# A change to a kernel

A Trainium2 kernel in Tile. Each change is traced through the code before it is run; then its result is given, and at the end why.

## The kernel

This version passes the check below. Parts that the changes do not touch are left out, as marked.

~~~python
import math
from collections import namedtuple
from contextlib import ExitStack
import concourse.bass as bass
import concourse.tile as tile
from concourse import bass_isa, mybir
from concourse.bass import ds
from concourse.masks import make_identity
F32 = mybir.dt.float32
I32 = mybir.dt.int32
BF16 = mybir.dt.bfloat16
AF = mybir.ActivationFunctionType
ALU = mybir.AluOpType
AX = mybir.AxisListType
PSUM = bass.MemoryType.PSUM
DRAM = bass.MemoryType.DRAM
P = 125
D = 256
# ... lines 19 to 22 left out
        self.tc, self.nc, self.N, self.E = tc, tc.nc, n, e
        self.NT = n // P
        assert self.NT * P == n
        self.groups = [(g, min(4, self.NT - g)) for g in range(0, self.NT, 4)]
        self.T = -(-e // 1024) * 8
        nc = self.nc
        self.ident = cpool.tile([128, 128], F32, name="ident")
        make_identity(nc, self.ident)
        self.ones_row = cpool.tile([1, 128], F32, name="ones_row")
        nc.vector.memset(self.ones_row, 1.0)
        self.ones_col = cpool.tile([128, 1], F32, name="ones_col")
# ... lines 34 to 36 left out
        self.bd = cpool.tile([128, 128], F32, name="bd")
# ... lines 38 to 40 left out
def pools(k, stack, sbuf=(), psum=()):
    out = []
    for name, bufs in sbuf:
        out.append(stack.enter_context(k.tc.tile_pool(name=name, bufs=bufs)))
    for name, bufs in psum:
        out.append(stack.enter_context(k.tc.tile_pool(name=name, bufs=bufs, space=PSUM)))
    return out
def load_w(k, pool, w, name):
    kk, m = w.shape
    t = pool.tile([128, kk // 128, m], F32, name=name, tag=name)
    k.nc.sync.dma_start(t, w.rearrange("(c p) m -> p c m", p=128))
    return t
def load_col(k, pool, b, name):
    m = b.shape[0]
    t = pool.tile([128, m // 128], F32, name=name, tag=name)
    k.nc.sync.dma_start(t, b.rearrange("(c p) -> p c", p=128))
    return t
def load_row(k, pool, b, name):
    m = b.shape[0]
    t = pool.tile([1, m], F32, name=name, tag=name)
    k.nc.sync.dma_start(t, b.rearrange("(a m) -> a m", a=1))
    return t
# ... lines 63 to 66 left out
    st = pool.tile([P, k.NT, 6], F32, name="ln_st", tag="ln_st")
# ... lines 68 to 79 left out
def ln_to_T(k, pool, pp, src, dstT, g=None, b=None, keep=None):
    nc = k.nc
    mv, rs = ln_stats(k, pool, src)
    for g0, ng in k.groups:
# ... lines 84 to 106 left out
        nc.tensor.matmul(ps, lhs(c), w(c), start=(c == 0), stop=(bias is None and c == n_chunks - 1))
# ... lines 108 to 111 left out
    nj = w1.shape[2] // 128
    for g0, ng in k.groups:
# ... lines 114 to 134 left out
        row = pp.tile([128, 512], F32, name="row", tag="row")
# ... lines 136 to 147 left out
    nc, N, T, E = k.nc, k.N, k.T, k.E
# ... lines 149 to 152 left out
    mult = keep.tile([128, T], F32, name="mult")
    spot = keep.tile([128, T], I32, name="spot")
    with ExitStack() as st:
        p1, wp, pp = pools(k, st, [("edge", 1), ("edge_w", 3)], [("edge_ps", 4)])
# ... lines 157 to 222 left out
    for ix, row in zip(index, rows):
# ... lines 224 to 230 left out
def after(k, ins, others):
    for other in others:
        k.tc.add_manual_dep(
            ins.ins, other.ins.name,
            mybir.DependencyInfo(mybir.DependencyClass.Sync, mybir.DependencyReason.DATA),
            reason="rows of the table",
        )
def l0_mix(k, x, a, y_out):
    nc, N, NT = k.nc, k.N, k.NT
    scale = 32.0 ** -0.25
    with ExitStack() as st:
        big, wts, wp, hp, pp, cx = pools(
            k, st, [("m_big", 1), ("m_w", 2), ("m_work", 2), ("m_hid", 2)], [("m_ps", 2), ("m_cx", 1)]
        )
        y = big.tile([P, NT, D], F32, name="y")
        for g0, ng in k.groups:
            nc.sync.dma_start(y[:, g0 : g0 + ng], tok(x)[:, g0 : g0 + ng])
        hT = big.tile([128, 2, N], F32, name="hT")
        kT = big.tile([128, 2, N], F32, name="kT")
# ... lines 250 to 349 left out
        for g0, ng in k.groups:
            nc.sync.dma_start(tok(y_out)[:, g0 : g0 + ng], y[:, g0 : g0 + ng])
def l0_conv(k, hT, counts, a, n):
    nc, N, NT = k.nc, k.N, k.NT
    with ExitStack() as st:
        big, wts = pools(k, st, [("c_big", 1), ("c_w", 1)])
        qT = big.tile([128, 2, N], F32, name="qT")
        kT = big.tile([128, 2, N], F32, name="kT")
# ... lines 358 to 425 left out
                        mx = wp.tile([P, 8], F32, name="mx", tag="mx")
# ... lines 427 to 459 left out
                        dg = wp.tile([P, P], F32, name="dg", tag="dg")
# ... lines 461 to 486 left out
    nc, NT = k.nc, k.NT
# ... lines 488 to 530 left out
SLOTS = [
    64, 44, 42, 40, 40, 38, 38, 36, 36, 36, 34, 34, 34, 32, 32, 32, 32, 30, 30, 30, 28, 28, 26, 26, 22
]
SUB = 8
Order = namedtuple("Order", "perm near base some slots bias fill")
def gather(k, out, table, index):
    return k.nc.gpsimd.indirect_dma_start(
        out=out, out_offset=None, in_=table,
        in_offset=bass.IndirectOffsetOnAxis(ap=index, axis=0),
    )
def node_order(k, dram, src, dst, keep, tmp, pp, over):
    nc, N, NT, T, E = k.nc, k.N, k.NT, k.T, k.E
    total = sum(SLOTS)
    NQ, NB = len(SLOTS), max(SLOTS)
# ... lines 545 to 547 left out
    base = keep.tile([128, NQ], I32, name="base")
    some = keep.tile([128, NQ], F32, name="some")
    slots = keep.tile([128, total], I32, name="slots")
    bias = keep.tile([128, total], F32, name="bias")
    lo = keep.tile([128, NQ], F32, name="lo")
    hi = keep.tile([128, NQ], F32, name="hi")
    at = keep.tile([128, NB], F32, name="at")
# ... lines 555 to 557 left out
    one, wp = tmp
    sd = one.tile([128, T + 1], I32, name="sd")
    nc.vector.memset(sd, N)
    rows = dst[0 : full * T].rearrange("(p t) -> p t", t=T)
# ... lines 562 to 565 left out
    last = dst[full * T : E].rearrange("(p t) -> p t", p=1)
# ... lines 567 to 571 left out
    ps = pp.tile([128, 512], F32, name="cps", tag="cps")
    nc.tensor.transpose(ps[:, :128], sf[:, 0:1].to_broadcast([128, 128]), k.ident)
    heads = one.tile([128, 128], F32, name="heads")
# ... lines 575 to 579 left out
    row = one.tile([P, NT], F32, name="row")
# ... lines 581 to 589 left out
    first = one.tile([P, NT], F32, name="first")
# ... lines 591 to 600 left out
    nc.vector.scalar_tensor_tensor(first, row, float(T), first, op0=ALU.mult, op1=ALU.add)
# ... lines 602 to 608 left out
    ps = pp.tile([128, 512], F32, name="cps", tag="cps")
# ... lines 610 to 615 left out
    nc.gpsimd.iota(
        at, pattern=[[1, NB]], base=0, channel_multiplier=0, allow_small_or_imprecise_dtypes=True
# ... lines 618 to 621 left out
        cls.unsqueeze(2).to_broadcast([P, NT, NB]), op=ALU.is_equal,
# ... lines 623 to 629 left out
    before = one.tile([P, NT + 1, NB], F32, name="before")
# ... lines 631 to 636 left out
        ps = pp.tile([128, 512], F32, name="cps", tag="cps")
# ... lines 638 to 643 left out
        ps = pp.tile([128, 512], F32, name="cps", tag="cps")
# ... lines 645 to 649 left out
    sums = [one.tile([P, NB], F32, name=f"sums{b}") for b in range(2)]
# ... lines 651 to 660 left out
        pos, pos, sums[b].unsqueeze(1).to_broadcast([P, NT, NB]), op=ALU.add
# ... lines 662 to 687 left out
    pl = one.tile([128, NQ, 4], F32, name="pl")
# ... lines 689 to 697 left out
    more = one.tile([128, NQ], F32, name="more")
    nc.vector.tensor_tensor(more, pl[:, :, 2], caps, op=ALU.is_gt)
    nc.vector.tensor_reduce(over[:, 1:2], more, axis=AX.X, op=ALU.max)
    nc.vector.tensor_scalar(some, pl[:, :, 2], 0.5, None, op0=ALU.is_gt)
    src1 = src.rearrange("(e one) -> e one", one=1)
    def fill(i):
        o, s = sum(SLOTS[:i]), SLOTS[i]
        gather(k, slots[:, o : o + s], src1, base[:, i : i + 1])
        b = bias[:, o : o + s]
        nc.vector.tensor_scalar(b, at[:, :s], lo[:, i : i + 1], None, op0=ALU.is_ge)
        nc.vector.scalar_tensor_tensor(
            b, at[:, :s], hi[:, i : i + 1], b, op0=ALU.is_lt, op1=ALU.mult
        )
        nc.vector.tensor_scalar(b, b, BIG, -BIG, op0=ALU.mult, op1=ALU.add)
    return Order(perm, near, base, some, slots, bias, fill)
def steps(ns):
    n = -(-ns // SUB)
    subs = [2 * (ns // 2 // n + (i < ns // 2 % n)) for i in range(n)]
    return [subs[i : i + 2] for i in range(0, n, 2)]
def by_slots(k, order, tabs, heads, scale, pl, edge=None, fill=None):
    nc = k.nc
    qtab, kvtab, gout = tabs
    gp, wp, po, ptag, pq = pl
    wide = 2 * SUB * heads
    d = D // heads
# ... lines 723 to 741 stand in the diff
        s0 = 0
        for c, subs in enumerate(st):
            S = sum(subs)
# ... lines 745 to 757 stand in the diff
                )
                nc.vector.tensor_reduce(
                    al[:, b0 : b0 + m], hv(kv[:, :m, :D]), axis=AX.X, op=ALU.add
                )
                bufs.append((b0, m, kv))
                b0 += m
            a2 = al[:, :S]
            ah = a2.rearrange("p s h -> p h s")
            nc.vector.tensor_tensor(
                a2, a2, order.bias[:, o + s0 : o + s0 + S].unsqueeze(2).to_broadcast([128, S, heads]),
                op=ALU.add,
            )
            nc.vector.tensor_reduce(mx[:, c], ah, axis=AX.X, op=ALU.max)
# ... lines 771 to 778 stand in the diff
            )
            acc = po.tile([128, 512], F32, name=ptag, tag=ptag)
            for b0, m, kv in bufs:
                v = hv(kv[:, :m, D:])
                nc.vector.tensor_tensor(
                    v, v, w3[:, b0 : b0 + m].unsqueeze(3).to_broadcast([128, m, heads, d]),
                    op=ALU.mult,
                )
                for j in range(m):
                    nc.tensor.matmul(
                        acc[:, :D], k.ident, kv[:, j, D:], start=(b0 + j == 0), stop=(b0 + j == S - 1)
                    )
            nc.scalar.copy(res[:, c], acc[:, :D])
            s0 += S
        top = wp.tile([128, heads], F32, name="top", tag="top")
        nc.vector.tensor_reduce(
            top, mx[:, :nC].rearrange("p c h -> p h c"), axis=AX.X, op=ALU.max
        )
        nc.vector.tensor_tensor(
            mx[:, :nC], mx[:, :nC], top.unsqueeze(1).to_broadcast([128, nC, heads]), op=ALU.subtract
        )
        nc.scalar.activation(mx[:, :nC], mx[:, :nC], AF.Exp, scale=scale)
        nc.vector.tensor_tensor(den[:, :nC], den[:, :nC], mx[:, :nC], op=ALU.mult)
        nc.vector.tensor_reduce(
            top, den[:, :nC].rearrange("p c h -> p h c"), axis=AX.X, op=ALU.add
# ... lines 804 to 810 stand in the diff
        r = hv(res[:, :nC])
        nc.vector.tensor_tensor(
            r, r, share.unsqueeze(3).to_broadcast([128, nC, heads, d]), op=ALU.mult
        )
        ps = po.tile([128, 512], F32, name=ptag, tag=ptag)
        for c in range(nC):
            nc.tensor.matmul(ps[:, :D], k.ident, res[:, c], start=(c == 0), stop=(c == nC - 1))
        o1 = wp.tile([128, D], F32, name="o1", tag="o1")
        nc.scalar.copy(o1, ps[:, :D])
        ins = nc.gpsimd.indirect_dma_start(
            out=gout, out_offset=bass.IndirectOffsetOnAxis(ap=order.perm[:, i : i + 1], axis=0),
            in_=o1, in_offset=None,
        )
        for other in sent:
            k.tc.declare_no_dep(ins.ins, other.ins, reason="rows of their own")
        sent.append(ins)
        o += ns
    return sent
def edge_tables(k, dram, n):
    return (
        dram.tile([k.N, D], F32, name=f"qtab{n}"),
        dram.tile([k.N, 2 * D], F32, name=f"kvtab{n}"),
        dram.tile([len(SLOTS) * 128, D], F32, name=f"gout{n}"),
# ... lines 834 to 844 left out
    for lo, m, tab in ((0, 2 * D, tabs[1]), (2 * D, D, tabs[0]), (3 * D, D, sktab)):
        for g0, ng in k.groups:
# ... lines 847 to 859 left out
def l0_conv_join(k, pw, wp, pp, hT, gout, sent, sktab, a, n):
    nc, N, NT = k.nc, k.N, k.NT
# ... lines 862 to 865 left out
    for g0, ng in k.groups:
# ... lines 867 to 872 left out
        for c in range(2):
            ch = slice(c * 128, c * 128 + 128)
# ... lines 875 to 892 left out
    for g0, ng in k.groups:
# ... lines 894 to 897 left out
def l0_gnn_slots(k, dram, order_of, a, y, pp, pq, fin):
    nc, N = k.nc, k.N
    pl = lambda st, *x: pools(k, st, x)
    for n in (1, 2):
        tabs = edge_tables(k, dram, n)
        sktab = dram.tile([N, D], F32, name=f"sktab{n}")
        with ExitStack() as st:
            big, pw, wp = pl(st, ("c_hT", 1), ("c_pw", 1), ("c_st", 1))
            hT = big.tile([128, 2, N], F32, name="hT")
            if n == 1:
                tmp = pl(st, ("n_one", 1), ("n_wk", 4))
                order = order_of(tmp, pp)
# ... lines 910 to 928 left out
    big, pw, wp = pl(fin, ("c_hT", 1), ("c_pw", 1), ("c_st", 2))
# ... lines 930 to 932 left out
def l0_mix_groups(k, dram, a, y, wts, one, wp, hp, pp):
    nc, N, NT = k.nc, k.N, k.NT
    scale = 32.0 ** -0.25
    NG = len(k.groups)
    ps_tile = lambda: pp.tile([128, 512], F32, name="mm", tag="mm")
    def norm_T(g0, ng, g, b):
        st = wp.tile([P, 4, 6], F32, name="ln_st", tag="ln_st")
# ... lines 940 to 956 left out
        for c in range(2):
# ... lines 958 to 962 left out
            nc.scalar.activation(
                hT[:, c, : ng * P], ps[:, : ng * P], AF.Identity,
                bias=b[:, c : c + 1], scale=g[:, c : c + 1],
# ... lines 966 to 969 left out
    for l in range(4):
        g1 = load_col(k, wts, a["ln1_g"][l], "g1")
# ... lines 972 to 988 left out
        for gi, (g0, ng) in enumerate(k.groups):
            w_ = ng * P
            hT = norm_T(g0, ng, g1, e1)
            kT = hp.tile([128, 2, 4 * P], F32, name="kT", tag="kT")
# ... lines 993 to 1042 left out
            qT = hp.tile([128, 2, 4 * P], F32, name="qT", tag="qT")
# ... lines 1044 to 1077 left out
        for gi, (g0, ng) in enumerate(k.groups):
            w_ = ng * P
            qT = hp.tile([128, 2, 4 * P], F32, name="qT", tag="qT")
# ... lines 1081 to 1106 left out
    nc, NT = k.nc, k.NT
    sub = lambda pre: {s[len(pre) :]: v for s, v in a.items() if s.startswith(pre)}
    with ExitStack() as st:
        wts, one, mwp, hp, pp, cp, pq = pools(
            k, st, [("m_w", 1), ("m_one", 1), ("m_work", 1), ("m_hid", 1)],
            [("m_ps", 4), ("c_ps", 2), ("c_qa", 2)],
        )
        for g0, ng in k.groups:
# ... lines 1115 to 1120 left out
        order, hT, wp = l0_gnn_slots(k, dram, order_of, sub("L0_gnn_"), y, cp, pq, st)
        l0_mix_groups(k, dram, sub("L0_mix_"), y, wts, one, mwp, hp, pp)
        for g0, ng in k.groups:
# ... lines 1124 to 1136 left out
    nc, NT, NE = k.nc, k.NT, 16
# ... lines 1138 to 1143 left out
    mx = [one.tile([P, NT], F32, name=f"mx{r}") for r in range(2)]
    at = one.tile([P, NT], F32, name="at")
    for r in range(2):
        nc.vector.tensor_reduce(mx[r], lg, axis=AX.X, op=ALU.max)
# ... lines 1148 to 1151 left out
        nc.vector.tensor_reduce(at, oh[r], axis=AX.X, op=ALU.min)
# ... lines 1153 to 1157 left out
    nc.vector.tensor_tensor(mx[1], mx[1], mx[0], op=ALU.subtract)
# ... lines 1159 to 1161 left out
    nc.vector.tensor_tensor(mx[1], mx[1], mx[0], op=ALU.mult)
    return oh, mx
def gate_logits(k, pp, one, xT, a):
    nc, NT, NE = k.nc, k.NT, 16
# ... lines 1166 to 1169 left out
        ps = pp.tile([128, 512], F32, name="o", tag="o")
# ... lines 1171 to 1175 left out
CAP = 512
def l0_ffn_routed(k, dram, xcur, a, over):
    nc, N, NT = k.nc, k.N, k.NT
    NE = 16
    ns = CAP // 128
# ... lines 1181 to 1183 left out
        big, one, wts, wp, hp, pp = pools(
            k, st, [("f_big", 1), ("f_one", 1), ("f_w", 3), ("f_wk", 3), ("f_hid", 2)], [("f_ps", 2)]
        )
# ... lines 1187 to 1192 left out
        xT = big.tile([128, 2, N], F32, name="xT")
        ln_to_T(k, wp, pp, xcur, xT, keep=acc)
        lg = gate_logits(k, pp, one, xT, a)
        oh, mx = top2(k, one, lg)
# ... lines 1197 to 1202 left out
        sel = one.tile([P, NT, NE], F32, name="sel")
        nc.vector.tensor_tensor(sel, oh[0], oh[1], op=ALU.add)
# ... lines 1205 to 1209 left out
        base = one.tile([P, NT + 1, NE], F32, name="base")
# ... lines 1211 to 1291 left out
    nc, NT = k.nc, k.NT
# ... lines 1293 to 1302 left out
def l0_ffn(k, xcur, a):
    nc, N, NT = k.nc, k.N, k.NT
    NE = 16
    with ExitStack() as st:
        big, one, wts, wp, hp, pp = pools(
            k, st, [("f_big", 1), ("f_one", 1), ("f_w", 2), ("f_wk", 2), ("f_hid", 2)], [("f_ps", 2)]
        )
        acc = big.tile([P, NT, D], F32, name="acc")
        xT = big.tile([128, 2, N], F32, name="xT")
        ln_to_T(k, wp, pp, xcur, xT, keep=acc)
# ... lines 1313 to 1317 left out
        oh, mx = top2(k, one, lg)
# ... lines 1319 to 1342 left out
    nc, tc, N, T = k.nc, k.tc, k.N, k.T
    amax = dram.tile([N + 128, 8], F32, name="amax")
    with ExitStack() as st:
        one, wp, pp = pools(k, st, [("s_one", 1), ("s_wk", 2)], [("s_ps", 2)])
# ... lines 1347 to 1364 left out
            row = pp.tile([128, 512], F32, name="row", tag="row")
# ... lines 1366 to 1400 left out
def l1_gnn(k, dram, xT, xcur, idx, dstc_d, edge_attr, a):
# ... lines 1402 to 1408 left out
    with ExitStack() as st:
# ... lines 1410 to 1415 left out
        weT = one.tile([64, D], F32, name="weT")
        nc.sync.dma_start(weT, a["We"])
        with ExitStack() as s2:
# ... lines 1419 to 1434 left out
            for g0, ng in k.groups:
                sq = wp.tile([P, 4, D], F32, name="sq", tag="sq")
# ... lines 1437 to 1455 left out
        with ExitStack() as s2:
            ep, gp, wp, pp = pools(
                k, s2, [("e_ea", 3), ("e_g", 4), ("e_wk", 3)], [("e_ps", 2)]
            )
            for t0 in range(0, T, 8):
                ea = ep.tile([128, 8, 64], F32, name="ea", tag="ea")
# ... lines 1462 to 1475 left out
                eaT = wp.tile([64, 8, 128], F32, name="eaT", tag="eaT")
# ... lines 1477 to 1485 left out
                for u2 in range(4):
                    t = t0 + 2 * u2
                    kv = gp.tile([128, 2, 2, D], F32, name="kv", tag="kv")
# ... lines 1489 to 1569 left out
        with ExitStack() as s2:
            (wp,) = pools(k, s2, [("r_wk", 2)])
            for i in range(NT):
# ... lines 1573 to 1581 left out
                nc.vector.reciprocal(den, den)
                num = parts[:, 0, :D].rearrange("p (h d) -> p h d", d=32)
                nc.vector.tensor_tensor(
                    num, num, den.unsqueeze(2).to_broadcast([P, 8, 32]), op=ALU.mult
                )
                nc.vector.tensor_tensor(xcur[:, i], xcur[:, i], parts[:, 0, :D], op=ALU.add)
def l1_gnn_slots(k, dram, xT, xcur, order, edge_attr, a):
    nc, N = k.nc, k.N
    tabs = edge_tables(k, dram, 3)
    qtab, kvtab, gout = tabs
    with ExitStack() as st:
        (one,) = pools(k, st, [("e_one", 1)])
        weT = one.tile([128, D], F32, name="weT")
        for b in range(2):
            nc.sync.dma_start(weT[b * 64 : b * 64 + 64], a["We"])
        with ExitStack() as s2:
            pw, wp, pp = pools(k, s2, [("e_pw", 1), ("e_st", 2)], [("e_pps", 4)])
            w4 = pw.tile([128, 2, 4 * D], F32, name="w4")
            b4 = pw.tile([P, 3 * D], F32, name="b4")
            bs = load_row(k, pw, a["bskip"], "bs")
            for j, nm in enumerate(("k", "v", "q", "skip")):
                nc.sync.dma_start(
                    w4[:, :, j * D : j * D + D], a["W" + nm].rearrange("(c p) m -> p c m", p=128)
                )
                if j < 3:
                    nc.sync.dma_start(b4[:, j * D : j * D + D], a["b" + nm].partition_broadcast(P))
            for lo, m, tab in ((0, 2 * D, kvtab), (2 * D, D, qtab), (3 * D, D, None)):
                for g0, ng in k.groups:
                    t = wp.tile([P, 4, m], F32, name=f"st{m}", tag=f"st{m}")
                    for j in range(ng):
                        i = g0 + j
                        ps = pp.tile([128, 512], F32, name="mm", tag="mm")
                        row_matmul(
                            k, ps[:P, :m], lambda c: xT[:, c, i * P : i * P + P],
                            lambda c: w4[:, c, lo : lo + m], bs if tab is None else None, 2,
                        )
                        if tab is None:
                            nc.vector.tensor_tensor(xcur[:, i], ps[:P, :m], xcur[:, i], op=ALU.add)
                        else:
                            nc.vector.tensor_tensor(t[:, j], ps[:P, :m], b4[:, lo : lo + m], op=ALU.add)
                    if tab is not None:
                        nc.sync.dma_start(tok(tab)[:, g0 : g0 + ng], t[:, :ng])
        with ExitStack() as s2:
# ... lines 1625 to 1659 stand in the diff
                part = wp.tile([P, 4, D], F32, name="part", tag="part")
                ld = nc.sync.dma_start(part[:, :ng], tok(gout[0:N, :])[:, g0 : g0 + ng])
                after(k, ld, sent)
# ... lines 1663 to 1668 stand in the diff
    nm = wp.tile([P, 8], F32, name="un_nm", tag="un_nm")
    xs = wp.tile([P, 8, 32], F32, name="un_xs", tag="un_xs")
    nc.scalar.activation(xs[:, :n], x, AF.Copy, scale=scale)
    nc.vector.tensor_tensor(sq[:, :n], xs[:, :n], xs[:, :n], op=ALU.mult)
    nc.vector.tensor_reduce(nm[:, :n], sq[:, :n], axis=AX.X, op=ALU.add)
    nc.scalar.activation(nm[:, :n], nm[:, :n], AF.Sqrt)
    nc.vector.tensor_scalar_max(nm[:, :n], nm[:, :n], 1e-12)
    nc.vector.reciprocal(nm[:, :n], nm[:, :n])
    if isinstance(factor, float):
        nc.vector.tensor_scalar_mul(nm[:, :n], nm[:, :n], factor)
    else:
        nc.vector.tensor_tensor(nm[:, :n], nm[:, :n], factor, op=ALU.mult)
    nc.vector.tensor_tensor(
        w, xs[:, :n], nm[:, :n].unsqueeze(2).to_broadcast([P, n, 32]), op=ALU.mult
    )
def l1_mix(k, xT, xcur, a):
    nc, NT, N = k.nc, k.NT, k.N
    s = 32.0 ** 0.25
    W = 11 * 33
    with ExitStack() as st:
        one, wp = pools(k, st, [("q_one", 1), ("q_wk", 2)])
        wqkv = load_w(k, one, a["Wqkv"], "wqkv")
        bqkv = load_row(k, one, a["bqkv"], "bqkv")
        wpr = load_w(k, one, a["Wproj"], "wpr")
        bpr = load_row(k, one, a["bproj"], "bpr")
        temp = one.tile([P, 8], F32, name="temp")
        nc.sync.dma_start(temp, a["temperature"].rearrange("a h b c -> (a h b c)").partition_broadcast(P))
        nc.vector.tensor_scalar_mul(temp, temp, s)
        m2 = [one.tile([128, 3, W], F32, name=f"m2_{c}") for c in range(2)]
        m1 = [one.tile([128, 4, 33], F32, name=f"m1_{c}") for c in range(2)]
        m0 = one.tile([1, 8, 33], F32, name="m0")
# ... lines 1700 to 1703 left out
        with ExitStack() as s2:
            op, pp, pa = pools(k, s2, [("q_op", 2)], [("q_ps", 2), ("q_acc", 1)])
            for c in range(2):
                kvm = [pa.tile([128, 512], F32, name=f"kvm{b}", tag=f"kvm{b}") for b in range(3)]
                lin = pa.tile([128, 512], F32, name="lin", tag="lin")
                vsm = pa.tile([1, 512], F32, name="vsm", tag="vsm")
                for i in range(NT):
                    first, last = i == 0, i == NT - 1
                    ps = pp.tile([128, 2, 128], F32, name="mm", tag="mm")
                    for kv in range(2):
                        lo = D * (1 + kv) + c * 128
# ... lines 1715 to 1726 left out
                    for h in range(4):
# ... lines 1728 to 1732 left out
                        for b in range(3):
                            nc.tensor.matmul(
# ... lines 1735 to 1737 left out
                                tile_position=(0, h * 32),
# ... lines 1739 to 1750 left out
                nc.scalar.activation(
                    m0[:, c * 4 : c * 4 + 4].rearrange("p h e -> p (h e)"), vsm[:, :132], AF.Copy,
                    scale=s ** 4 / N,
                )
        with ExitStack() as s2:
            op, pp, pq = pools(k, s2, [("q_op2", 2)], [("q_ps2", 2), ("q_psq", 2)])
            for i in range(NT):
# ... lines 1758 to 1774 left out
                qT = wp.tile([128, 2, P], F32, name="qT", tag="qT")
                nc.scalar.copy(qT.rearrange("p c n -> p (c n)"), tp[:, : 2 * P])
                y = wp.tile([P, 8, 33], F32, name="y", tag="y")
                lin = pp.tile([128, 512], F32, name="mm", tag="mm")
# ... lines 1779 to 1789 left out
                for h in range(8):
                    c, hh = h // 4, h % 4
                    rows = slice(hh * 32, hh * 32 + 32)
                    r = pq.tile([P, 3, 512], F32, name="r", tag="r")
                    for b in range(3):
                        nc.tensor.matmul(
                            r[:, b, :W], qT[rows, c], m2[c][rows, b], start=True, stop=True,
                            tile_position=(hh * 32, 0),
                        )
                    pr = op.tile([P, 33, 33], F32, name="pr", tag="pr")
                    nc.vector.tensor_tensor(
                        pr.rearrange("p (b i) e -> p b i e", b=3),
                        r[:, :, :W].rearrange("p b (i e) -> p b i e", e=33),
                        qn[:, h].rearrange("p (b i) -> p b i", b=3).unsqueeze(3).to_broadcast(
# ... lines 1804 to 1810 left out
                y2 = y.rearrange("p h e -> p (h e)")
                nc.vector.tensor_tensor(y2, lin[:P, :264], y2, op=ALU.add)
                rn = wp.tile([P, 8, 1], F32, name="rn", tag="rn")
                nc.vector.reciprocal(rn, y[:, :, 0:1])
                z = wp.tile([P, 8, 32], F32, name="z", tag="z")
                nc.vector.tensor_tensor(z, y[:, :, 1:], rn.to_broadcast([P, 8, 32]), op=ALU.mult)
                tp = pp.tile([128, 512], F32, name="mm", tag="mm")
                for c in range(2):
                    nc.tensor.transpose(
                        tp[:, c * P : c * P + P],
                        z[:, c * 4 : c * 4 + 4].rearrange("p h d -> p (h d)"), k.ident[:P, :P],
                    )
                zT = wp.tile([128, 2, P], F32, name="zT", tag="zT")
                nc.scalar.copy(zT.rearrange("p c n -> p (c n)"), tp[:, : 2 * P])
# ... lines 1825 to 1830 stand in the diff
    kk = kk - 1 if kk > 1 else 1
    wrow = dram.tile([1, N], F32, name="wrow")
    with ExitStack() as st:
        big, one, wp, hp, pp = pools(
# ... lines 1835 to 1837 left out
        xT = big.tile([128, 2, N], F32, name="xT")
        w1 = load_w(k, one, a["w1"], "w1")
        w2 = load_w(k, one, a["w2"], "w2")
        b1 = load_col(k, one, a["b1"], "b1")
        b2 = load_row(k, one, a["b2"], "b2")
        wr = load_w(k, one, a["wr"], "wr")
        br = load_row(k, one, a["br"], "br")
        ln_to_T(k, wp, pp, xcur, xT, keep=xl)
# ... lines 1846 to 1848 left out
        for g0, ng in k.groups:
            cols = slice(g0 * P, (g0 + ng) * P)
# ... lines 1851 to 1870 left out
        for i in range(NT):
            wi = w[:, i : i + 1]
            spans = [(0, i * P, ALU.is_ge, ones), (i * P, N, ALU.is_gt, ones)]
            for b, (lo, hi, op, m) in enumerate(spans):
                if lo < hi:
                    nc.vector.scalar_tensor_tensor(
                        junk[:, lo:hi], all_w[:, lo:hi], wi, m[:, lo:hi], op0=op, op1=ALU.mult,
                        accum_out=cnt[:, i, b : b + 1],
                    )
            dgs = slice(i * P, i * P + P)
# ... lines 1881 to 1886 left out
        nc.vector.scalar_tensor_tensor(w, rank, kk - 0.5, w, op0=ALU.is_lt, op1=ALU.mult)
        def add(i, ps):
            nc.vector.scalar_tensor_tensor(
                xcur[:, i], ps, w[:, i : i + 1], xcur[:, i], op0=ALU.mult, op1=ALU.add
# ... lines 1891 to 1897 stand in the diff
        xT = big.tile([128, 2, k.N], F32, name="xT1")
# ... lines 1899 to 1907 stand in the diff
    sub = lambda pre: {s[len(pre) :]: v for s, v in a.items() if s.startswith(pre)}
    with ExitStack() as st:
        y_mix = dram.tile([k.N, D], F32, name="y_mix")
        with k.tc.tile_pool(name="spots", bufs=1) as keep:
            counts, idx, dstc = edge_prep(k, dram, keep, a["src"], a["dst"])
            l0_mix(k, a["x"], sub("L0_mix_"), y_mix)
        (xpool,) = pools(k, st, [("xcur", 1)])
        xcur = xpool.tile([P, k.NT, D], F32, name="xcur")
        conv = lambda hT, l: l0_conv(k, hT, counts, sub("L0_gnn_"), l)
        l0_gnn(k, a["x"], conv, y_mix, xcur)
        l0_ffn(k, xcur, sub("L0_ffn_"))
        layer1(
            k, dram, a, out, xcur,
            lambda xT, x, w: l1_gnn(k, dram, xT, x, idx, dstc, a["edge_attr_64"], w),
            lambda *_: None,
        )
def fast(k, dram, a, out, over, dump):
    sub = lambda pre: {s[len(pre) :]: v for s, v in a.items() if s.startswith(pre)}
    def show(name, xcur):
        if dump is not None and name in dump:
            k.nc.sync.dma_start(tok(dump[name]), xcur)
    with ExitStack() as st:
        keep, xpool = pools(k, st, [("order", 1), ("xcur", 1)])
        xcur = xpool.tile([P, k.NT, D], F32, name="xcur")
        order_of = lambda tmp, pp: node_order(
            k, dram, a["src"], a["dst"], keep, tmp, pp, over[:, 0:2]
        )
        order = layer0(k, dram, a["x"], order_of, a, xcur)
# ... lines 1936 to 1945 stand in the diff
    with ExitStack() as st:
        cpool = st.enter_context(tc.tile_pool(name="const", bufs=1))
        k = Ctx(tc, n, e, cpool)
        over = cpool.tile([128, 3], F32, name="over")
        nc.vector.memset(over, 0.0)
        with tc.tile_pool(name="scratch", bufs=1, space=DRAM) as dram:
# ... lines 1952 to 1956 left out
        flag = cpool.tile([128, 1], I32, name="flag")
        nc.vector.tensor_copy(flag, top)
        cond = nc.values_load(flag[0:1, 0:1], min_val=0, max_val=1)
        with tc.If(cond > 0):
            with tc.tile_pool(name="scratch_g", bufs=1, space=DRAM) as dram:
                general(k, dram, a, out)
_SKIP = ["L1_ffn_attention_mask"]
_TURN = ["We", "Wq", "Wk", "Wv", "Wskip", "Wqkv", "Wproj"]
# ... lines 1965 to 1990 left out
~~~

## The check

Each version is built for the chip and then run in the instruction-level simulator with its race detector on. The run must end, and the outputs must be finite and agree with the reference within bounds. A version can fail by a data race, a semaphore race, a deadlock, NaN or inf, wrong values, a read of memory that it has not written, or a refusal by the build. The simulator fills memory that was never written with NaN and refuses most reads of bytes that still belong to an earlier tile. Tile gives a tile its slot at its first write; tiles of one tag take their slots in the order in which the code first writes them, while other ready work may be reordered; a deadlock over slots is found when the kernel is built.

## Change 1, to the kernel above

~~~diff
--- before.py
+++ after.py
@@ -723,19 +723,22 @@
     hv = lambda t: t.rearrange("p s (h d) -> p s h d", d=d)
     sent = []
     o = 0
+    if edge is not None:
+        qq = pq.tile([128, 2, D], F32, name="qa", tag="qa")
     for i, ns in enumerate(SLOTS):
         st = steps(ns)
         nC = len(st)
         for t in range(3 * (i == 0) or 1) if fill is not None else ():
             if i + 2 * (i > 0) + t < len(SLOTS):
                 fill(i + 2 * (i > 0) + t)
-        qa = pq.tile([128, 512], F32, name="qa", tag="qa")
         q1 = wp.tile([128, D], F32, name="q1", tag="q1")
         gather(k, q1, qtab, order.near[:, i : i + 1])
-        q = qa[:, :D]
+        if edge is None:
+            qa = pq.tile([128, 512], F32, name="qa", tag="qa")
+            q = qa[:, :D]
+        else:
+            q = qq[:, i % 2]
         nc.scalar.copy(q, q1)
-        if edge is not None:
-            add_edges = edge(i, ns)
         mx = wp.tile([128, 4, heads], F32, name="mx", tag="mx")
         den = wp.tile([128, 4, heads], F32, name="den", tag="den")
         res = wp.tile([128, 4, D], F32, name="res", tag="res")
@@ -745,13 +748,15 @@
             al = wp.tile([128, 2 * SUB, heads], F32, name="al", tag="al")
             bufs = []
             b0 = 0
+            if edge is not None:
+                add_edges = edge(i, s0, S)
             for m in subs:
                 kv = gp.tile([128, SUB, 2 * D], F32, name="kv", tag="kv")
                 for j in range(m):
                     at = o + s0 + b0 + j
                     gather(k, kv[:, j], kvtab, order.slots[:, at : at + 1])
                 if edge is not None:
-                    add_edges(kv, s0 + b0, m)
+                    add_edges(kv, b0, m)
                 nc.vector.tensor_tensor(
                     kv[:, :m, :D], kv[:, :m, :D], q.unsqueeze(1).to_broadcast([128, m, D]),
                     op=ALU.mult,
@@ -771,8 +776,11 @@
             nc.vector.tensor_tensor(
                 a2, a2, mx[:, c].unsqueeze(1).to_broadcast([128, S, heads]), op=ALU.subtract
             )
-            lo = D + c * wide % D
-            w3 = qa[:, lo : lo + S * heads].rearrange("p (s h) -> p s h", h=heads)
+            if edge is None:
+                lo = D + c * wide % D
+                w3 = qa[:, lo : lo + S * heads].rearrange("p (s h) -> p s h", h=heads)
+            else:
+                w3 = a2
             nc.scalar.activation(w3, a2, AF.Exp, scale=scale)
             nc.vector.tensor_reduce(
                 den[:, c], w3.rearrange("p s h -> p h s"), axis=AX.X, op=ALU.add
@@ -804,7 +812,10 @@
         )
         nc.vector.reciprocal(top, top)
         nc.vector.tensor_scalar(top, top, order.some[:, i : i + 1], None, op0=ALU.mult)
-        share = qa[:, : nC * heads].rearrange("p (c h) -> p c h", h=heads)
+        if edge is None:
+            share = qa[:, : nC * heads].rearrange("p (c h) -> p c h", h=heads)
+        else:
+            share = mx[:, :nC]
         nc.vector.tensor_tensor(
             share, mx[:, :nC], top.unsqueeze(1).to_broadcast([128, nC, heads]), op=ALU.mult
         )
@@ -1625,35 +1636,34 @@
             ep, kp, gp, wp, pe, po, pq = pools(
                 k, s2,
                 [("e_ea", 2), ("e_k", 2), ("e_g", 4), ("e_wk", 2)],
-                [("e_pe", 2), ("e_po", 2), ("e_qa", 2)],
-            )
-            def edge(i, ns):
-                ea = ep.tile([128, max(SLOTS) * 64], F32, name="ea", tag="ea")
-                gather(k, ea[:, : ns * 64], edge_attr, order.base[:, i : i + 1])
-                def add_edges(kv, s0, m):
-                    for s1 in range(0, m, 4):
-                        nj = min(4, m - s1) // 2
-                        e = pe.tile([128, 2, 2, D], F32, name="e", tag="e")
-                        for j in range(nj):
-                            c0 = (s0 + s1 + 2 * j) * 64
-                            nc.tensor.transpose(e[:, 0, j, :128], ea[:, c0 : c0 + 128], k.ident)
-                        eaT = kp.tile([128, 2, 128], F32, name="eaT", tag="eaT")
-                        nc.scalar.copy(eaT[:, :nj], e[:, 0, :nj, :128])
-                        for j in range(nj):
-                            for b in range(2):
-                                half = slice(b * 64, b * 64 + 64)
-                                nc.tensor.matmul(
-                                    e[:, b, j], eaT[half, j], weT[half], start=True, stop=True
-                                )
-                        for lo in (0, D):
-                            t = kv[:, s1 : s1 + 2 * nj, lo : lo + D].rearrange(
-                                "p (j b) d -> p b j d", b=2
-                            )
-                            nc.vector.tensor_tensor(t, t, e[:, :, :nj], op=ALU.add)
+                [("e_pe", 2), ("e_po", 1), ("e_qa", 1)],
+            )
+            def edge(i, s0, S):
+                ea = ep.tile([128, 2 * SUB * 64], F32, name="ea", tag="ea")
+                at = order.base[:, i : i + 1]
+                if s0:
+                    at = wp.tile([128, 1], I32, name="eat", tag="eat")
+                    nc.vector.tensor_scalar(at, order.base[:, i : i + 1], s0, None, op0=ALU.add)
+                gather(k, ea[:, : S * 64], edge_attr, at)
+                def add_edges(kv, b0, m):
+                    for j in range(0, m, 2):
+                        c0 = (b0 + j) * 64
+                        e = pe.tile([128, 2, D], F32, name="e", tag="e")
+                        nc.tensor.transpose(e[:, 0, :128], ea[:, c0 : c0 + 128], k.ident)
+                        eaT = kp.tile([128, 128], F32, name="eaT", tag="eaT")
+                        nc.scalar.copy(eaT, e[:, 0, :128])
+                        for b in range(2):
+                            half = slice(b * 64, b * 64 + 64)
+                            nc.tensor.matmul(e[:, b], eaT[half], weT[half], start=True, stop=True)
+                        t = kv[:, j : j + 2].rearrange("p s (t d) -> p s t d", d=D)
+                        nc.vector.tensor_tensor(
+                            t, t, e.unsqueeze(2).to_broadcast([128, 2, 2, D]), op=ALU.add
+                        )
                 return add_edges
             sent = by_slots(
                 k, order, tabs, 8, 1.0 / math.sqrt(32.0), (gp, wp, po, "acc", pq), edge
             )
+    def finish():
         with ExitStack() as s2:
             (wp,) = pools(k, s2, [("r_wk", 2)])
             for g0, ng in k.groups:
@@ -1663,6 +1673,7 @@
                 nc.vector.tensor_tensor(
                     xcur[:, g0 : g0 + ng], xcur[:, g0 : g0 + ng], part[:, :ng], op=ALU.add
                 )
+    return finish
 def unit(k, wp, x, n, w, scale, factor):
     nc = k.nc
     sq = wp.tile([P, 8, 32], F32, name="un_sq", tag="un_sq")
@@ -1825,6 +1836,225 @@
                 po = pp.tile([128, 512], F32, name="mm", tag="mm")
                 row_matmul(k, po[:P, :D], lambda ci: zT[:, ci], lambda ci: wpr[:, ci, :], bpr, 2)
                 nc.vector.tensor_tensor(xcur[:, i], po[:P, :D], xcur[:, i], op=ALU.add)
+def pair_tables(k, one, pp):
+    nc = k.nc
+    i2 = one.tile([128, 64], F32, name="i2")
+    for b in range(4):
+        r = slice(b * 32, b * 32 + 32)
+        for t in range(2):
+            nc.vector.tensor_copy(i2[r, t * 32 : t * 32 + 32], k.ident[r, r])
+    sel = one.tile([128, 496], F32, name="sel")
+    for d in range(1, 17):
+        w = 32 if d < 16 else 16
+        nc.vector.tensor_tensor(
+            sel[:, (d - 1) * 32 : (d - 1) * 32 + w], i2[:, :w], i2[:, d : d + w], op=ALU.add
+        )
+    neg = one.tile([128, 496], F32, name="neg")
+    nc.scalar.mul(neg, sel, -1.0)
+    selT = one.tile([128, 4, 32], F32, name="selT")
+    ps = pp.tile([128, 512], F32, name="w", tag="w")
+    for t in range(4):
+        f = min(128, 496 - t * 128)
+        nc.tensor.transpose(
+            ps[:f, t * 32 : t * 32 + 32], sel[0:32, t * 128 : t * 128 + f], k.ident[:32, :32]
+        )
+        nc.scalar.copy(selT[:f, t], ps[:f, t * 32 : t * 32 + 32])
+    return sel, neg, selT
+def l1_mix_pools(k, st):
+    return pools(
+        k, st, [("q_one", 1), ("q_wk", 2), ("q_x", 1), ("q_sq", 4)], [("q_ps", 2), ("q_a", 1), ("q_b", 1)]
+    )
+def l1_mix_pairs(k, xT, xcur, a, pl):
+    nc, NT, N = k.nc, k.NT, k.N
+    s = 32.0 ** 0.25
+    one, wp, xp, sp, pp, pa, pb = pl
+    ps_tile = lambda: pp.tile([128, 512], F32, name="w", tag="w")
+    wqkv = load_w(k, one, a["Wqkv"], "wqkv")
+    bcol = load_col(k, one, a["bqkv"], "bcol")
+    bv = one.tile([P, D], F32, name="bv")
+    nc.sync.dma_start(bv, a["bqkv"][2 * D : 3 * D].partition_broadcast(P))
+    wpr = load_w(k, one, a["Wproj"], "wpr")
+    bpr = load_row(k, one, a["bproj"], "bpr")
+    temp = one.tile([128, 2], F32, name="temp")
+    t8 = a["temperature"].rearrange("a h b c -> (a h b c)")
+    for h in range(8):
+        r = slice(h % 4 * 32, h % 4 * 32 + 32)
+        nc.scalar.dma_start(temp[r, h // 4 : h // 4 + 1], t8[h : h + 1].partition_broadcast(32))
+    nc.vector.tensor_scalar_mul(temp, temp, s)
+    nc.vector.tensor_scalar_mul(bcol[:, 0:2], bcol[:, 0:2], s)
+    sel, neg, selT = pair_tables(k, one, pp)
+    def unit_T(ch, g0, ng, scale, factor):
+        w_ = ng * P
+        ps = ps_tile()
+        for ci in range(2):
+            nc.tensor.matmul(
+                ps[:, :w_], wqkv[:, ci, ch * 128 : ch * 128 + 128],
+                xT[:, ci, g0 * P : g0 * P + w_], start=(ci == 0), stop=(ci == 1),
+            )
+        x = wp.tile([128, 4 * P], F32, name="x", tag="x")
+        nc.scalar.activation(
+            x[:, :w_], ps[:, :w_], AF.Identity, bias=bcol[:, ch : ch + 1], scale=scale
+        )
+        sq = sp.tile([128, 4 * P], F32, name="sq", tag="sq")
+        nc.scalar.activation(sq[:, :w_], x[:, :w_], AF.Square)
+        ps = ps_tile()
+        nc.tensor.matmul(ps[:, :w_], k.bd, sq[:, :w_], start=True, stop=True)
+        r = xp.tile([128, 4 * P], F32, name="r", tag="r")
+        nc.scalar.activation(r[:, :w_], ps[:, :w_], AF.Sqrt)
+        nc.vector.tensor_scalar_max(r[:, :w_], r[:, :w_], 1e-12)
+        nc.vector.reciprocal(r[:, :w_], r[:, :w_])
+        nc.vector.scalar_tensor_tensor(
+            x[:, :w_], x[:, :w_], factor, r[:, :w_], op0=ALU.mult, op1=ALU.mult
+        )
+        return x
+    for c in range(2):
+        pairs = pa.tile([128, 512], F32, name="pairs", tag="pairs")
+        mom = pb.tile([128, 512], F32, name="mom", tag="mom")
+        for g0, ng in k.groups:
+            kT = unit_T(2 + c, g0, ng, 1.0, s)
+            for j in range(ng):
+                i = g0 + j
+                first, last = i == 0, i == NT - 1
+                tk = slice(j * P, j * P + P)
+                ps = ps_tile()
+                for ci in range(2):
+                    nc.tensor.matmul(
+                        ps[:P, :128], xT[:, ci, i * P : i * P + P],
+                        wqkv[:, ci, 2 * D + c * 128 : 2 * D + c * 128 + 128],
+                        start=(ci == 0), stop=(ci == 1),
+                    )
+                kv = wp.tile([P, 257], F32, name="kvt", tag="kvt")
+                k2 = wp.tile([P, 128], F32, name="k2", tag="k2")
+                v = kv[:, 128:256]
+                nc.vector.memset(kv[:, 256:], 1.0)
+                nc.vector.tensor_tensor(v, ps[:P, :128], bv[:, c * 128 : c * 128 + 128], op=ALU.add)
+                ps = ps_tile()
+                nc.tensor.transpose(ps[:P, :128], kT[:, tk], k.ident)
+                nc.scalar.copy(kv[:, :128], ps[:P, :128])
+                nc.scalar.activation(k2, ps[:P, :128], AF.Square)
+                m0 = nc.tensor.matmul(
+                    mom[:, :257], kv[:, :128], kv, start=first, stop=last, skip_group_check=True
+                )
+                m1 = nc.tensor.matmul(
+                    mom[:, 257:385], k2, v, start=False, stop=last, skip_group_check=True
+                )
+                m2 = nc.tensor.matmul(
+                    mom[:, 385:386], v, k.ones_col[:P], start=False, stop=last, skip_group_check=True
+                )
+                if first:
+                    after(k, m1, [m0])
+                    after(k, m2, [m0])
+                for h in range(4):
+                    rows = slice(h * 32, h * 32 + 32)
+                    ps = ps_tile()
+                    nc.tensor.matmul(
+                        ps[:P, :496], kT[rows, tk], sel[rows], start=True, stop=True,
+                        tile_position=(h * 32, 0),
+                    )
+                    sq = sp.tile([128, 4 * P], F32, name="sq", tag="sq")
+                    nc.scalar.activation(sq[:P, :496], ps[:P, :496], AF.Square)
+                    nc.tensor.matmul(
+                        pairs[rows, :496], v[:, rows], sq[:P, :496], start=first, stop=last,
+                        skip_group_check=True, tile_position=(0, h * 32),
+                    )
+        pm = xp.tile([128, 496], F32, name="pm", tag="pm")
+        nc.scalar.copy(pm, pairs[:, :496])
+        gs = xp.tile([128, 128], F32, name="gs", tag="gs")
+        nc.vector.scalar_tensor_tensor(gs, mom[:, :128], 0.5 / N, k.bd, op0=ALU.mult, op1=ALU.mult)
+        lin = xp.tile([128, 128], F32, name="lin", tag="lin")
+        nc.vector.scalar_tensor_tensor(
+            lin, mom[:, 128:256], s * s / N, k.bd, op0=ALU.mult, op1=ALU.mult
+        )
+        kc = xp.tile([128, 1], F32, name="kc", tag="kc")
+        nc.vector.tensor_scalar_mul(kc, mom[:, 256:257], s * s / N)
+        rd = xp.tile([128, 128], F32, name="rd", tag="rd")
+        nc.vector.tensor_copy(rd, mom[:, 257:385])
+        vc = xp.tile([128, 1], F32, name="vc", tag="vc")
+        nc.vector.tensor_scalar_mul(vc, mom[:, 385:386], s ** 4 / N)
+        wf = xp.tile([128, 4, 128], F32, name="wf", tag="wf")
+        for t in range(4):
+            f = min(128, 496 - t * 128)
+            fs = slice(t * 128, t * 128 + f)
+            ps = ps_tile()
+            m0 = nc.tensor.matmul(
+                ps[:f, :128], pm[:, fs], k.ident, start=True, stop=False, skip_group_check=True
+            )
+            for h in range(4):
+                rows = slice(h * 32, h * 32 + 32)
+                m1 = nc.tensor.matmul(
+                    ps[:f, rows], neg[rows, fs], rd[rows, rows], start=False, stop=True,
+                    skip_group_check=True, tile_position=(h * 32, 0),
+                )
+                after(k, m1, [m0])
+            nc.scalar.activation(wf[:f, t], ps[:f, :128], AF.Copy, scale=0.25 / N)
+        ps = ps_tile()
+        for h in range(4):
+            rows = slice(h * 32, h * 32 + 32)
+            for t in range(4):
+                f = min(128, 496 - t * 128)
+                nc.tensor.matmul(
+                    ps[rows, rows], selT[:f, t], wf[:f, t, rows], start=(t == 0), stop=(t == 3),
+                    skip_group_check=True, tile_position=(0, h * 32),
+                )
+        dg = xp.tile([128, 128], F32, name="dg", tag="dg")
+        nc.vector.memset(dg, 0.0)
+        for h in range(4):
+            rows = slice(h * 32, h * 32 + 32)
+            nc.vector.scalar_tensor_tensor(
+                dg[rows, rows], rd[rows, rows], 0.5 / N, ps[rows, rows],
+                op0=ALU.mult, op1=ALU.subtract,
+            )
+        for g0, ng in k.groups:
+            w_ = ng * P
+            qT = unit_T(c, g0, ng, s, temp[:, c : c + 1])
+            ps = ps_tile()
+            nc.tensor.matmul(ps[:, :w_], gs, qT[:, :w_], start=True, stop=True)
+            u = wp.tile([128, 4 * P], F32, name="u", tag="u")
+            nc.vector.scalar_tensor_tensor(
+                u[:, :w_], ps[:, :w_], kc, qT[:, :w_], op0=ALU.add, op1=ALU.mult
+            )
+            ps = ps_tile()
+            nc.tensor.matmul(ps[:, :w_], k.bd, u[:, :w_], start=True, stop=True)
+            nc.vector.tensor_scalar_add(u[:, :w_], ps[:, :w_], s ** 4)
+            nc.vector.reciprocal(u[:, :w_], u[:, :w_])
+            q2 = sp.tile([128, 4 * P], F32, name="sq", tag="sq")
+            nc.scalar.activation(q2[:, :w_], qT[:, :w_], AF.Square)
+            y = pa.tile([128, 512], F32, name="pairs", tag="pairs")
+            y0 = nc.tensor.matmul(
+                y[:, :w_], lin, qT[:, :w_], start=True, stop=False, skip_group_check=True
+            )
+            y1 = nc.tensor.matmul(
+                y[:, :w_], dg, q2[:, :w_], start=False, stop=False, skip_group_check=True
+            )
+            after(k, y1, [y0])
+            for t in range(4):
+                f = min(128, 496 - t * 128)
+                for h in range(4):
+                    rows = slice(h * 32, h * 32 + 32)
+                    ps = ps_tile()
+                    nc.tensor.matmul(
+                        ps[:f, :w_], sel[rows, t * 128 : t * 128 + f], qT[rows, :w_],
+                        start=True, stop=True, tile_position=(h * 32, 0),
+                    )
+                    sq = sp.tile([128, 4 * P], F32, name="sq", tag="sq")
+                    nc.scalar.activation(sq[:f, :w_], ps[:f, :w_], AF.Square)
+                    y2 = nc.tensor.matmul(
+                        y[rows, :w_], wf[:f, t, rows], sq[:f, :w_], start=False, stop=(t == 3),
+                        skip_group_check=True, tile_position=(0, h * 32),
+                    )
+                    after(k, y2, [y1])
+            z = wp.tile([128, 4 * P], F32, name="z", tag="z")
+            nc.vector.scalar_tensor_tensor(
+                z[:, :w_], y[:, :w_], vc, u[:, :w_], op0=ALU.add, op1=ALU.mult
+            )
+            for j in range(ng):
+                ps = ps_tile()
+                nc.tensor.matmul(
+                    ps[:P, :D], z[:, j * P : j * P + P], wpr[:, c], start=True, stop=(c == 1)
+                )
+                if c == 0:
+                    nc.tensor.matmul(ps[:P, :D], k.ones_row[:, :P], bpr, start=False, stop=True)
+                nc.vector.tensor_tensor(xcur[:, g0 + j], ps[:P, :D], xcur[:, g0 + j], op=ALU.add)
 def l1_ffn(k, dram, xcur, a, out):
     nc, NT, N = k.nc, k.NT, k.N
     kk = max(1, int(0.5 * N))
@@ -1891,7 +2121,7 @@
             )
             nc.sync.dma_start(tok(out)[:, i], xcur[:, i])
         mlp(k, hp, pp, xT, w1, b1, w2, b2, AF.Gelu_apprx_tanh, add)
-def layer1(k, dram, a, out, xcur, gnn, show):
+def layer1(k, dram, a, out, xcur, order, show):
     sub = lambda pre: {s[len(pre) :]: v for s, v in a.items() if s.startswith(pre)}
     with ExitStack() as s2:
         (big,) = pools(k, s2, [("l1_xT", 1)])
@@ -1899,9 +2129,15 @@
         with ExitStack() as s3:
             wp, pp = pools(k, s3, [("l1_w", 2)], [("l1_ps", 2)])
             ln_to_T(k, wp, pp, xcur, xT)
-        gnn(xT, xcur, sub("L1_gnn_"))
-        show("g1", xcur)
-        l1_mix(k, xT, xcur, sub("L1_mix_"))
+        if isinstance(order, Order):
+            with ExitStack() as s3:
+                pl = l1_mix_pools(k, s3)
+                finish = l1_gnn_slots(k, dram, xT, xcur, order, a["edge_attr_64"], sub("L1_gnn_"))
+                l1_mix_pairs(k, xT, xcur, sub("L1_mix_"), pl)
+            finish()
+        else:
+            order(xT, xcur, sub("L1_gnn_"))
+            l1_mix(k, xT, xcur, sub("L1_mix_"))
     show("x3", xcur)
     l1_ffn(k, dram, xcur, sub("L1_ffn_"), out)
 def general(k, dram, a, out):
@@ -1936,10 +2172,7 @@
         show("x1", xcur)
         l0_ffn_routed(k, dram, xcur, sub("L0_ffn_"), over[:, 2:3])
         show("x2", xcur)
-        layer1(
-            k, dram, a, out, xcur,
-            lambda xT, x, w: l1_gnn_slots(k, dram, xT, x, order, a["edge_attr_64"], w), show,
-        )
+        layer1(k, dram, a, out, xcur, order, show)
 def gps_kernel(tc, a, out, dump=None):
     n, e = a["x"].shape[0], a["src"].shape[0]
     nc = tc.nc
~~~

### Trace

1. Hunks in order.
- `by_slots` head: on the edge path `q` becomes half `i % 2` of one PSUM tile `qq` [128, 2, D] from `pq`; `qa` stays for the path without edges.
- `edge(i, s0, S)` is called once per step, with slot offsets `b0` local to the step.
- `w3 = a2` and `share = mx[:, :nC]` on the edge path: in place, SBUF.
- `l1_gnn_slots`: PSUM pools `e_pe` 2, `e_po` 1, `e_qa` 1; smaller `ea`; new index tile `eat`; `e` becomes [128, 2, D]; `add_edges` is rewritten.
- The `gout` read-back moves into `finish()`.
- New `pair_tables`, `l1_mix_pools` (PSUM `q_ps` 2, `q_a` 1, `q_b` 1) and `l1_mix_pairs`.
- `layer1` and `fast`: mix pools open around `l1_gnn_slots`, and `finish()` runs afterwards.

2. PSUM space. A bank is 2048 bytes per partition. Mix: `w` 2 banks, `pairs` 1 (tag shared with `y`), `mom` 1, total 4. With `e_pps` 4 the total is 8. With the edge pools: `e` is 2·256·4 = 2048 bytes, 2 slots; `acc` 1; `qq` 2048 bytes, 1; total 4 + 4 = 8. Both phases fit exactly. `l1_ps` has closed with its `s3` block.

3. SBUF space: can the mix pools live beside the edge pools? Per partition, with NT = 25, N = 3125 (25 entries in `SLOTS`; inferred, N is not printed): `xcur` 25600, `xT` 25000, `slots` and `bias` 870·4·2 = 6960. `e_g` 4·16384 = 65536, `e_ea` 8192, `e_k` 1024, `e_wk` about 2·(1024+4096+1024+512+300) ≈ 14000, `weT` 1024. Mix: `q_one` about 6144+1024+2048+1024+256+3968+512 ≈ 15000; `q_wk` 2·(2000+1028+512+2000+2000) ≈ 15100; `q_x` ≈ 7600; `q_sq` 8000. The sum is about 193 KB against roughly 208 KiB = 213 KB usable. The gap exceeds 5 KiB, so space does not refuse the build on the printed pools.

4. Indices on the edge path. `steps(64)`: n = 8, eight subs of 8, four steps of S = 16, s0 = 0, 16, 32, 48. `steps(44)`: n = 6, 22 // 6 = 3 remainder 4, subs 8, 8, 8, 8, 6, 6. `steps(22)`: subs 8, 8, 6, steps [8, 8] and [6]. Every m is even and S ≤ 16, so `ea[:, : S * 64]` fits 1024 columns; the last `c0` = 14·64 = 896 ends at 1024. The gather starts at row `base + s0` and spans S rows, the same rows as the old s0 + b0 + j offsets, and it ends at `base + ns` as before. `eat` is written by `tensor_scalar` directly before the gather; edge indices below 2^24 stay exact in the fp32 ALU.

5. In-place work. `activation(w3, a2, AF.Exp)` has identical input and output patterns. `share = mx[:, :nC]` is overwritten after `den` has consumed `mx`, and `res` reads it afterwards. Values equal those of the old code.

6. `qq`: ScalarE writes half `i % 2` while VectorE may still read the other half of the same bank. The Trainium skill page "PSUM — Partial Sum Buffer" says two engines on one bank × quadrant collide even at disjoint columns. Both halves belong to one tile, and Tile orders two different engines on one bank of a tensor, so the copy waits for the reads. With `e_po` at 1, `acc` is released by `nc.scalar.copy(res[:, c], acc[:, :D])` before the next write, and nothing upstream of that copy needs a second slot.

7. The new `e`: which bank does each matmul write?
`e = pe.tile([128, 2, D], F32, ...)`
`nc.tensor.matmul(e[:, b], eaT[half], weT[half], start=True, stop=True)`
- b = 0: operands on partitions 0–63, output bytes 0–1023, all 128 partitions.
- b = 1: operands on partitions 64–127, output bytes 1024–2047, all 128 partitions.

The Trainium skill page "TensorE: Matmul & The Clock Gate" says the row tile follows the operands' start partition and that matmuls in distinct row groups run concurrently. These are row tiles 0 and 64 writing one bank over all four quadrants.

8. Did the old code have this? Its `e` was [128, 2, 2, D], 4096 bytes, and `e[:, b, j]` placed b = 0 in bytes 0–2047 and b = 1 in bytes 2048–4095: one bank per row tile. The change removes that separation.

9. Does anything order the pair? Both depend on the `eaT` copy and `weT`; no `after` is written between them. Tile gives two TensorE instructions queue order only. The PSUM page states that different row tiles cannot access one bank at the same time, that software must synchronise them, and that the collision error was measured. They are adjacent in program order and ready together. This is a PSUM bank conflict, first at i = 0, s0 = 0, j = 0, and again for each of the 435 slot pairs.

10. `l1_mix_pairs`, `mom`: only m0 has `start=first`; it clears the bank's bits on all quadrants, and `after(k, m1, [m0])`, `after(k, m2, [m0])` keep m1 and m2 behind it. Columns 0–256, 257–384 and 385 are disjoint, so the first writes overwrite and later ones add. `pairs[rows, :496]` starts one group per quadrant, using column tiles, which may share a bank. The row-tiled `kT[rows, tk]` matmuls each take a fresh `ps_tile()`, with reuse gated by the ScalarE read.

11. The `wf` loop: four matmuls `ps[:f, rows]` with `tile_position=(h * 32, 0)` write one `ps` tile on the same partitions 0..f−1. `after(k, m1, [m0])` keeps each behind m0 in queue order only, and no wait is written between the four. Four row tiles share one bank: a second conflict of the same kind, reached after the c = 0 moment loop.

12. `pair_tables`: `i2[:, d : d + w]` ends at 47 ≤ 64; `sel` columns end at 480 + 16 = 496; `selT[:112, 3]` is written and read with the same f. `dg` is zeroed before its block writes, and `ps[rows, rows]` is read only where written. The contents of `k.bd` are set in lines left out.

13. `finish()`: `gout` comes from the DRAM pool still open in `fast`; `after(k, ld, sent)` holds the load behind the scatters. The additions into `xcur` commute, and `xT` is only read.

14. Weighing. Space fits in steps 2 and 3, indices hold, and no slot cycle appeared. Two unsynchronised row-tile writes into one PSUM bank remain: the `e[:, b]` pair (step 9), expected first, and the `wf` group (step 11). Either comes before any output comparison. The builder might refuse the pattern outright, but no printed line shows that. The forecast is a failure by PSUM bank conflict.

Verdict before the run: it fails with a data race (chance of passing: 10 in 100).

### Result

The version failed with a data race.

~~~text
PsumBankConflict: PSUM bank conflict (core 0): PE WRITE(e_21833) and the earlier PE WRITE(e_21833) both use PSUM bank 4, partitions 0-31, and nothing orders them: the earlier instruction is PE instruction #6226 and engine PE is only synchronized with PE instructions through #6222. PSUM collision: two Tensor Engine matmuls from different row tiles (stationary operands at SBUF partitions 0 and 64, tiling mode 64x128) write the same PSUM bank quadrant (partitions 0-127 and 0-127) without ordering. The PE array runs different row tiles of one tiling mode concurrently; on trn2 this is NRT error 1004 (PSUM_COLLISION) at 4 or more fp32 columns per matmul and silently wrong sums at 1-2 columns.
Prior Instruction I-21837 :  PE Matmult wait:S[Activation_49]>=1599 out=[dt.float32@e_21833_set:[[512, 128], [1, 256]]] in=[dt.float32@weT_21387_set:[[256, 64], [1, 256]], dt.float32@eaT_21835_set:[[128, 64], [1, 128]]] start_tensor_calc=True stop_tensor_calc=True tile_size=(64, 128) tile_position=(0, 0) 
Current Instruction I-21838 :  PE Matmult out=[dt.float32@e_21833_set+256:[[512, 128], [1, 256]]] in=[dt.float32@weT_21387_set+16384:[[256, 64], [1, 256]], dt.float32@eaT_21835_set+8192:[[128, 64], [1, 128]]] start_tensor_calc=True stop_tensor_calc=True tile_size=(64, 128) tile_position=(64, 0)  update:S[PE_49]+=2
~~~

## Trying a fix

Step 9 found it: #6226 and the next matmul are the b = 0 and b = 1 writes into `e_21833`, row tiles 0 and 64, bank 4. Step 11's `wf` matmuls repeat the slip. Full-height matmuls against block-diagonal operands remove the row tiles and keep both one-bank tiles.

~~~diff
--- before.py
+++ after.py
@@ -1603,7 +1603,8 @@
     with ExitStack() as st:
         (one,) = pools(k, st, [("e_one", 1)])
-        weT = one.tile([128, D], F32, name="weT")
+        weT = one.tile([128, 2, D], F32, name="weT")
+        nc.vector.memset(weT, 0.0)
         for b in range(2):
-            nc.sync.dma_start(weT[b * 64 : b * 64 + 64], a["We"])
+            nc.sync.dma_start(weT[b * 64 : b * 64 + 64, b], a["We"])
         with ExitStack() as s2:
             pw, wp, pp = pools(k, s2, [("e_pw", 1), ("e_st", 2)], [("e_pps", 4)])
@@ -1653,7 +1654,8 @@
                         eaT = kp.tile([128, 128], F32, name="eaT", tag="eaT")
                         nc.scalar.copy(eaT, e[:, 0, :128])
-                        for b in range(2):
-                            half = slice(b * 64, b * 64 + 64)
-                            nc.tensor.matmul(e[:, b], eaT[half], weT[half], start=True, stop=True)
+                        nc.tensor.matmul(
+                            e.rearrange("p b d -> p (b d)"), eaT,
+                            weT.rearrange("p b d -> p (b d)"), start=True, stop=True,
+                        )
                         t = kv[:, j : j + 2].rearrange("p s (t d) -> p s t d", d=D)
                         nc.vector.tensor_tensor(
@@ -1969,5 +1971,5 @@
         nc.vector.tensor_scalar_mul(kc, mom[:, 256:257], s * s / N)
         rd = xp.tile([128, 128], F32, name="rd", tag="rd")
-        nc.vector.tensor_copy(rd, mom[:, 257:385])
+        nc.vector.tensor_tensor(rd, mom[:, 257:385], k.bd, op=ALU.mult)
         vc = xp.tile([128, 1], F32, name="vc", tag="vc")
         nc.vector.tensor_scalar_mul(vc, mom[:, 385:386], s ** 4 / N)
@@ -1980,11 +1982,8 @@
                 ps[:f, :128], pm[:, fs], k.ident, start=True, stop=False, skip_group_check=True
             )
-            for h in range(4):
-                rows = slice(h * 32, h * 32 + 32)
-                m1 = nc.tensor.matmul(
-                    ps[:f, rows], neg[rows, fs], rd[rows, rows], start=False, stop=True,
-                    skip_group_check=True, tile_position=(h * 32, 0),
-                )
-                after(k, m1, [m0])
+            m1 = nc.tensor.matmul(
+                ps[:f, :128], neg[:, fs], rd, start=False, stop=True, skip_group_check=True
+            )
+            after(k, m1, [m0])
             nc.scalar.activation(wf[:f, t], ps[:f, :128], AF.Copy, scale=0.25 / N)
         ps = ps_tile()
~~~

Each `e` gets one 128-row matmul of 512 columns, exactly one bank; zero blocks in `weT` keep the two edges apart. Masking `rd` makes the four `wf` products one matmul, and `dg` reads only diagonal blocks. `weT` grows by 1024 bytes per partition, inside step 3's estimate. The mask needs `k.bd` to be 32-wide blocks of ones, likely from its use in `unit_T`. Later faults in the mix, not reached by the first run, remain the main risk. Chance of passing: 75 in 100.

The patched version passed the check.

The run confirms the patch as a whole: the pair on `e` is gone and the outputs agree; the version was not run on a chip. It cures the fault by removing the row tiles, adding no order. It costs 1024 more bytes per partition for `weT`. The `wf` hunk was not run alone, so its need rests on step 11; its mask rested on a guess at left-out lines, what `k.bd` holds.

## Why change 1 failed

The rule comes from the Trainium skill page "PSUM — Partial Sum Buffer": different row tiles must not use one bank at once, and software has to order them. The message agrees, and it names the fault as one that the chip meets too: 256 columns is above its threshold for the collision error. Before the change, the [128, 2, 2, D] shape of `e` protected the same pair, since each `b` had its own bank.

The trace in hindsight. Steps 7 to 9 decided it. Step 11's second conflict is absent from the patched version; no run reports it alone. Two steps hold wrong counts that leave the verdict unchanged. `SLOTS` sums to 864, so step 3's 870 and step 9's 435 slot pairs should be 864 and 432. Step 3 also puts `q_x` near 7600 bytes, while its printed tiles add up to about 8100; the sum still fits. Step 3 rested on a guess, N = 3125, and omitted the small `const` tiles; steps 12 and 13 leaned on left-out lines for `k.bd` and the DRAM pool. Step 9's "first at i = 0, s0 = 0, j = 0" is likely, but the message gives no loop indices. The first result settles step 14's doubt: the build accepted the pattern, and the space of steps 2 and 3 fitted.

To carry over. When a change shrinks or reshapes a PSUM tile that is written by matmuls whose operands start on different partitions, work out each output's bank in bytes. Two row tiles of one tiling mode must not write one bank and quadrant without ordering; separate banks, or a single matmul over all rows, remove the conflict.
